# A change to a kernel

A Trainium2 kernel in Tile. Each change is traced through the code before it is run; then its result is given, and at the end why.

## The inputs

From the reference program:

~~~python
kernel_name = 'mk_conv_preact_d2_conv_nchw16_601811'
def setup_inputs(seed: int = 0):
    np.random.seed(seed)
    _w = jnp.asarray
    def _rec_inputs():
        import jax
        import jax.numpy as jnp
        _gk = jax.random.key(seed)
        x = -0.0003929 + 0.9999 * jax.random.normal(jax.random.fold_in(_gk, 1), (16, 16, 256, 256), jnp.float32)
        return x
    x = _rec_inputs()
    def _L0_conv_setup():
        import jax, jax.numpy as jnp
        import numpy as np
        K_SIZE = 3
        PAD = K_SIZE // 2
        def _diag_L(n, k):
            half = k // 2
            d = np.zeros(n, dtype=np.float32)
            d[:half] = 1.0
            d[n - half:] = 1.0
            if 2 * half < k:
                d[half] = 1.0
            return d
        def _circular_pad(w, H, W, k, p):
            w = jnp.roll(jnp.pad(jnp.flip(w, -1), ((0, 0), (0, 0), (0, 0), (0, W - k))), -p, axis=-1)
            w = jnp.roll(jnp.pad(jnp.flip(w, -2), ((0, 0), (0, 0), (0, H - k), (0, 0))), -p, axis=-2)
            return w
        key = jax.random.key(seed)
        kx, kw = jax.random.split(key)
        x = jax.random.normal(kx, (16, 16, 256, 256), dtype=jnp.float32)
        weight = jax.random.normal(kw, (16, 16, 3, 3), dtype=jnp.float32) * (2.0 / (16 * 9)) ** 0.5
        return {'x': x, 'weight': weight}
    _L0_conv_all = _L0_conv_setup()
    _L0_conv_in = {k: v for k, v in _L0_conv_all.items() if k in ('weight', )}
    del _L0_conv_all
    def _L1_conv_setup():
        import jax, jax.numpy as jnp
        import numpy as np
        TWO_PI = 2.0 * np.pi
        def _fftfreq(n, d):
            k = (jnp.arange(n) + n // 2) % n - n // 2
            return k.astype(jnp.float32) / (n * d)
        key = jax.random.key(seed)
        ks = jax.random.split(key, 7)
        B, Cin, Cout, Ny, Nx, M1, M2 = (16, 16, 16, 256, 256, 4, 4)
        scale = 1.0 / (Cin * Cout)
        def crand(k, shape):
            kr, ki = jax.random.split(k)
            return (scale * jax.random.uniform(kr, shape) + 1j * scale * jax.random.uniform(ki, shape)).astype(jnp.complex64)
        x = jax.random.normal(ks[0], (B, Cin, Ny, Nx), dtype=jnp.float32)
        ty = jnp.arange(Ny, dtype=jnp.float32).reshape(1, Ny)
        tx = jnp.arange(Nx, dtype=jnp.float32).reshape(1, Nx)
        weights_pole1 = crand(ks[1], (Cin, Cout, M1))
        weights_pole2 = crand(ks[2], (Cin, Cout, M2))
        weights_residue = crand(ks[3], (Cin, Cout, M1, M2))
        return {'x': x, 'ty': ty, 'tx': tx, 'weights_pole1': weights_pole1, 'weights_pole2': weights_pole2, 'weights_residue': weights_residue}
    _L1_conv_all = _L1_conv_setup()
    _L1_conv_in = {k: v for k, v in _L1_conv_all.items() if k in ('ty', 'tx', 'weights_pole1', 'weights_pole2', 'weights_residue', )}
    del _L1_conv_all
    return {
        "x": x,
        "L0_conv_weight": _L0_conv_in["weight"],
        "L1_conv_ty": _L1_conv_in["ty"],
        "L1_conv_tx": _L1_conv_in["tx"],
        "L1_conv_weights_pole1": _L1_conv_in["weights_pole1"],
        "L1_conv_weights_pole2": _L1_conv_in["weights_pole2"],
        "L1_conv_weights_residue": _L1_conv_in["weights_residue"],
    }
~~~

## The kernel

This version passes the check below. Parts that the changes do not touch are left out, as marked.

~~~python
from contextlib import ExitStack
import numpy as np
import concourse.bass as bass
import concourse.tile as tile
from concourse import mybir
from concourse._compat import with_exitstack
FP = mybir.dt.float32
AF = mybir.ActivationFunctionType
ALU = mybir.AluOpType
AX = mybir.AxisListType
PSUM = bass.MemoryType.PSUM
DRAM = bass.MemoryType.DRAM
B = 16
C = 16
N = 256
P = 128
PI = float(np.pi)
@with_exitstack
def conv_then_laplace_kernel(ctx: ExitStack, tc: tile.TileContext, a: dict, out: bass.AP):
    nc = tc.nc
    x = a["x"]
    cp = ctx.enter_context(tc.tile_pool(name="const", bufs=1))
    dp = ctx.enter_context(tc.tile_pool(name="scratch", bufs=1, space=DRAM))
    def load_consts():
        for t, src in later_loads:
            nc.sync.dma_start(out=t, in_=src)
    later_loads = []
    def const(name, shape):
        t = cp.tile(shape, FP, name=name, tag=name)
        later_loads.append((t, a[name]))
        return t
    cols = const("cols", [P, 24])
    kmask = const("kmask", [P, C])
    fold2 = const("fold2", [P, 2, 64])
    o2 = cp.tile([P, B, 2, 16], FP, name="o2", tag="o2")
    proj = cp.tile([P, 2, B, 16, 2], FP, name="proj", tag="proj")
    jmat = cp.tile([P, 3, P], FP, name="jmat", tag="jmat")
    def pitched(name, rows, row, *split):
        t = dp.tile([P, rows * (row + 256) + 1024], FP, name=name, tag=name)
        t = t[:, 0 : rows * (row + 256)].rearrange("p (r n) -> p r n", r=rows)[:, :, 0:row]
        return t.rearrange("p r (i j n) -> p r i j n", i=split[0], j=split[1]) if split else t
    vD = []
    for b in range(B // 4):
        t = dp.tile([P, C, 8 * N + 256], FP, name=f"vD{b}", tag=f"vD{b}")
        vD.append(t[:, :, 0 : 8 * N].rearrange("p c (b h x) -> p c b h x", b=4, h=2))
    aD = pitched("aD", 2 * C, N * B)
    yD = pitched("yD", 2 * C, N * B, 4, 4)
    cD = dp.tile([P, 4, 8, N], FP, name="cD", tag="cD")
    hD = dp.tile([7, 2, 16, C * C * 4], FP, name="hD", tag="hD")
    eD = [dp.tile([n, P, C, 2, P], FP, name=f"eD{n}", tag=f"eD{n}") for n in (2, 1)]
    def omega(o, k, d):
        nc.vector.tensor_scalar(o, k, d, 2.0 * PI, ALU.mult, ALU.mult)
    step = cp.tile([P, 2, 2], FP, name="step", tag="step")
    rd = cp.tile([P, 2], FP, name="rd", tag="rd")
    later_loads.append((step[:, 0], a["ty"][:, 0:2].to_broadcast([P, 2])))
    later_loads.append((step[:, 1], a["tx"][:, 0:2].to_broadcast([P, 2])))
    def inverse_steps():
        nc.vector.tensor_tensor(rd, step[:, :, 1], step[:, :, 0], ALU.subtract)
        nc.vector.tensor_scalar(rd, rd, float(N), None, ALU.mult)
        nc.vector.reciprocal(rd, rd)
    ptab = ExitStack()
    tp = ptab.enter_context(tc.tile_pool(name="tables", bufs=1))
    vmr = tp.tile([P, 2, B, C], FP, name="vmr", tag="vmr")
    tabE = tp.tile([P, C + 1, P], FP, name="tabE", tag="tabE")
    tabO = tp.tile([P, C + 1, P], FP, name="tabO", tag="tabO")
    hB = tp.tile([P, 2, C, P], FP, name="hB", tag="hB")
    coef = [tp.tile([P, C, 4, 4, 2], FP, name=f"coef{j}", tag=f"coef{j}") for j in range(2)]
    later_loads.append((tabE[:, 0], a["trig"][:, 0]))
    later_loads.append((tabO[:, C], a["trig"][:, 1]))
    p1 = ExitStack()
    wp = p1.enter_context(tc.tile_pool(name="conv_w", bufs=1))
    xp = p1.enter_context(tc.tile_pool(name="xt", bufs=5))
    vp = p1.enter_context(tc.tile_pool(name="v_pair", bufs=3))
    fp = p1.enter_context(tc.tile_pool(name="v_far", bufs=2))
    jp = p1.enter_context(tc.tile_pool(name="junk", bufs=1))
    sp = p1.enter_context(tc.tile_pool(name="stats", bufs=2))
    sw = p1.enter_context(tc.tile_pool(name="setup", bufs=1))
    pc = p1.enter_context(tc.tile_pool(name="p_conv", bufs=6, space=PSUM))
    pst = p1.enter_context(tc.tile_pool(name="p_stat", bufs=1, space=PSUM))
    psu = p1.enter_context(tc.tile_pool(name="p_setup", bufs=1, space=PSUM))
    p1.enter_context(tc.manual_schedule())
    PARTS = range(0, 19, 2)
    def load_part(t, b, h, i, j):
        nc.sync.dma_start(
            out=t[:, i:j].rearrange("p (n r) x -> p n (r x)", r=2),
            in_=x[b][:, 8 * h + i // 2 : 8 * h + j // 2, 0 : 2 * (N + 2)],
        )
    def load_x(b, h):
        t = xp.tile([P, 18, N + 2], FP, name="xt", tag="xt")
        for i, j in zip(PARTS, PARTS[1:]):
            load_part(t, b, h, i, j)
        return t
    halves = {0: [load_x(0, 0), load_x(0, 1)]}
    def load1(name, shape, pool=wp):
        t = pool.tile(shape, FP, name=name, tag=name)
        nc.sync.dma_start(out=t, in_=a[name])
        return t
    wband = load1("wband", [P, 2, 3, 32], tp)
    imask = load1("imask", [P, 2, 3, 32], tp)
    g128 = load1("g128", [P, P], tp)
    m16 = load1("m16", [P, C], tp)
    pick = load1("pick", [P, P])
    own = m16[:, 0:C:2]
    load_consts()
    halves[1] = [load_x(1, h) for h in range(2)]
    nc.sync.dma_start(out=jmat, in_=a["jmat"])
    ones = tp.tile([P, P], FP, name="ones", tag="ones")
    nc.vector.memset(ones, 1.0)
    tiny = wp.tile([P, 8], FP, name="tiny", tag="tiny")
    nc.vector.memset(tiny, 1e-5)
    wsum = wp.tile([P, 2, 4, 32], FP, name="wsum", tag="xe")[:, 0]
    taps = wp.tile([P, 8], FP, name="taps", tag="taps")
    def sum_taps():
        nc.vector.tensor_reduce(wsum[:, 0], wband.rearrange("p h t m -> p m (h t)"), AX.X, ALU.add)
        nc.vector.tensor_scalar(wsum[:, 0], wsum[:, 0], 0.25, None, ALU.mult)
        for c in range(1, 4):
            nc.vector.tensor_copy(wsum[:, c], wsum[:, 0])
        ps = pst.tile([P, 512], FP, name="ps_stat", tag="ps_stat")
        nc.tensor.matmul(
            ps[:, 0:8], lhsT=wsum.rearrange("p c m -> p (c m)"), rhs=own, start=True, stop=True
        )
        nc.vector.tensor_scalar(taps, ps[:, 0:8], 16.0, None, ALU.mult)
    def newton(sd, var, tmp):
        st3 = nc.vector.scalar_tensor_tensor
        nc.vector.reciprocal(tmp, sd)
        st3(tmp, tmp, 0.5, var, ALU.mult, ALU.mult)
        st3(sd, sd, 0.5, tmp, ALU.mult, ALU.add)
    def x_stats(b):
        st = sp.tile([P, C, 6], FP, name="xst", tag="xst")
        def moments(j):
            r0 = 1 + 2 * (j % 8)
            nc.vector.bn_stats(st[:, j, :], halves[b][j // 8][:, r0 : r0 + 2, 1 : N + 1])
        for j in range(8):
            yield 36 - j, lambda: moments(j)
        for j in range(8, C):
            yield 25 - j // 2, lambda: moments(j)
        q = sp.tile([P, 80], FP, name="xq", tag="xq")
        both, sm, ss, var, sd, tmp, rs, nb = (
            q[:, 0:2], q[:, 2:18], *(q[:, 18 + 8 * j : 26 + 8 * j] for j in range(6))
        )
        mu = sm[:, 0:8]
        r, bias = q[:, 74:75], q[:, 75:76]
        each = wp.tile([P, 2, P], FP, name="xe", tag="xe")
        st3 = nc.vector.scalar_tensor_tensor
        def gather():
            nc.vector.bn_aggr(both, st)
            for j in range(2):
                st3(each[:, j], pick, both[:, j : j + 1], pick, ALU.mult, ALU.mult)
        yield 16, gather
        ps = []
        def spread():
            ps.append(pst.tile([P, 512], FP, name="ps_stat", tag="ps_stat"))
            nc.tensor.matmul(
                ps[0][:, 0:N],
                lhsT=ones,
                rhs=each.rearrange("p s k -> p (s k)"),
                start=True,
                stop=True,
            )
        yield 13, spread
        def variances():
            z = ps[0][:, 0:N].rearrange("p (s g m) -> p s g m", s=2, g=8)
            d, dd = (each[:, j].rearrange("p (g m) -> p g m", g=8) for j in range(2))
            nc.vector.tensor_reduce(sm.rearrange("p (s g) -> p s g", s=2), z, AX.X, ALU.add)
            total = mu.unsqueeze(2).to_broadcast([P, 8, 16])
            st3(d, total, -1 / 16, z[:, 0], ALU.mult, ALU.add)
            st3(dd, d, 1.0, d, ALU.mult, ALU.mult)
            nc.vector.tensor_reduce(ss, dd, AX.X, ALU.add)
            st3(ss, ss, 1.0, sm[:, 8:16], ALU.mult, ALU.add)
            st3(var, ss, 1 / 16, tiny, ALU.mult, ALU.add)
        yield 11, variances
        yield 8, lambda: nc.scalar.activation(sd, var, AF.Sqrt)
        wc = sp.tile([P, 2, 3, 32], FP, name="wc", tag="wc")
        def conv_weights():
            newton(sd, var, tmp)
            nc.vector.reciprocal(rs, sd)
            st3(tmp, rs, 16.0, own, ALU.mult, ALU.mult, accum_out=r)
            st3(
                wc.rearrange("p h t m -> p (h t m)"),
                wband.rearrange("p h t m -> p (h t m)"),
                r,
                imask.rearrange("p h t m -> p (h t m)"),
                ALU.mult,
                ALU.add,
            )
            st3(nb, mu, -1 / 16, rs, ALU.mult, ALU.mult)
            st3(tmp, nb, 1.0, taps, ALU.mult, ALU.mult, accum_out=bias)
            st3(tmp, mu, -1.0, own, ALU.mult, ALU.mult, accum_out=shift[:, b : b + 1])
            st3(shift2[:, b : b + 1], shift[:, b : b + 1], 1.0, shift[:, b : b + 1], ALU.mult, ALU.add)
            ready[b] = wc, bias
        yield 6, conv_weights
    sums = tp.tile([P, B, 12], FP, name="sums", tag="sums")
    shift = tp.tile([P, B], FP, name="shift", tag="shift")
    shift2 = tp.tile([P, B], FP, name="shift2", tag="shift2")
    def mirror(g, b, u, pair, hi):
        both, lo = pair[:, :, :, 0], pair[:, :, :, 1]
        nc.vector.scalar_tensor_tensor(
            both, lo, 1.0, hi, ALU.mult, ALU.add, accum_out=sums[:, b, u : u + 1]
        )
        nc.gpsimd.tensor_tensor(lo, lo, hi, ALU.subtract)
        folded.extend((g + 7 + k, b, u, pair, *divmod(k, 2)) for k in range(4))
        squared.append((g + 5, lambda: square(both, 4 + 2 * u, b, bias=shift2[:, b : b + 1])))
        squared.append((g + 7, lambda: square(lo, 5 + 2 * u, b)))
    def square(t, col, b, **by):
        junk = jp.tile([P, 4, N], FP, name="junk", tag="junk")
        nc.scalar.activation(
            junk,
            t.rearrange("p r j x -> p (r j) x"),
            AF.Square,
            accum_out=sums[:, b, col : col + 1],
            **by,
        )
    def conv(g):
        for c in range(4):
            for r in range(4):
                at = g if r < 2 else g - 3
                if not 0 <= at < 24 * B:
                    continue
                b, u, n = at // 24, at // 6 % 4, at % 6
                phase, tap = n // 3, n % 3
                if n == 0 and c == 0:
                    acc[r] = pc.tile([P, 2, N], FP, name="ps_conv", tag="ps_conv")
                q = 8 * (u % 2) + c + phase + (r < 2)
                rows = slice(32 * r, 32 * r + 32)
                nc.tensor.matmul(
                    acc[r][32 * c : 32 * c + 32],
                    lhsT=ready[b][0][rows, phase, tap],
                    rhs=halves[b][u // 2][rows, q : q + 5 : 4, 2 - tap : 2 - tap + N],
                    start=n == 0,
                    stop=n == 5,
                )
        for r in (0, 1) if g % 6 == 5 else (2, 3) if g % 6 == 2 else ():
            at = g if r < 2 else g - 3
            if not 0 <= at < 24 * B:
                continue
            b, u = at // 24, at // 6 % 4
            if r == 0:
                pair = vp.tile([P, 2, 2, 2, N], FP, name="pair", tag="pair")
                acc["v", 0] = pair, pair[:, :, :, 1]
            elif r == 2:
                far = fp.tile([P, 2, 2, N], FP, name="far", tag="far")
                acc["v", 1] = far, far
            to = acc["v", r // 2][1]
            nc.scalar.activation(to[:, r % 2], acc[r], AF.Identity, bias=ready[b][1])
            if r == 3:
                later.append((g + 2, lambda g=g, b=b, u=u, pair=acc["v", 0][0], hi=to: mirror(g, b, u, pair, hi)))
        while later and (later[0][0] <= g or g >= 24 * B + 2):
            later.pop(0)[1]()
        while squared and (squared[0][0] <= g or g >= 24 * B + 2):
            squared.pop(0)[1]()
        while folded and (folded[0][0] <= g or g >= 24 * B + 2):
            _, b, u, pair, r, t = folded.pop(0)
# ... lines 253 to 257 left out
    vs = tp.tile([P, 5, B], FP, name="vs", tag="vs")
    vrhs = tp.tile([P, 2, B, C], FP, name="vrhs", tag="vrhs")
    def v_stats(b0, b1, bank):
# ... lines 261 to 275 left out
        ps = bank()[:, 0:nb]
        nc.tensor.matmul(ps, lhsT=g128, rhs=mean, start=True, stop=True)
        yield
        nc.vector.tensor_copy(mu, ps)
# ... lines 280 to 292 left out
        ps = bank()[:, 0 : 2 * nb * C]
# ... lines 294 to 308 left out
    def make_poles():
        pz = sw.tile([P, 6 * 32, 16], FP, name="s_pz", tag="s_h")
# ... lines 311 to 315 left out
        top = sw.tile([P, 2], FP, name="s_top", tag="s_top")
# ... lines 317 to 344 left out
    def make_hat(side):
        hatT = wp.tile([P, 6 * N], FP, name="hatT", tag="hatT")
        hatT = hatT[:, 0 : 2 * N].rearrange("p (j e t) -> p j e t", j=2, e=2)
        nc.sync.dma_start(out=hatT, in_=a[f"hatT{side}"])
        om = sw.tile([P, 3], FP, name="s_kcol", tag="s_kcol")
# ... lines 350 to 353 left out
        for half in range(2):
            five = sw.tile([P, 6, n], FP, name="s_h", tag="s_h")
            pr, npi, m, sq, nb = tiles = [five[:, j] for j in range(5)]
            g, b2 = (sw.tile([P, n], FP, name=t, tag=t) for t in ("s_den0", "s_den1"))
# ... lines 358 to 398 left out
            for eo in range(2):
                hv = to[eo].rearrange("p i (m r) -> p i m r", r=2)[:, 8 * half : 8 * half + 8]
                for ri, parts in enumerate(((pr, sq), (npi, nb))):
                    def mm(ps, eo=eo, parts=parts):
                        for j, src in enumerate(parts):
                            nc.tensor.matmul(
                                ps, lhsT=hatT[:, j, eo], rhs=src, start=j == 0, stop=j == 1
                            )
                    def evict(ps, o=hv[:, :, :, ri]):
                        nc.scalar.copy(o, ps.rearrange("p (i m) -> p i m", i=8))
                    jobs.append((mm, evict, left))
            while left[0]:
                yield
    def make_coef():
        rs = sw.tile([P, C, 4, 2], FP, name="s_rs", tag="s_rs")
        nc.sync.dma_start(out=rs, in_=a["res_kq"])
        yield
        yield
        u = sw.tile([P, 4, C, 4], FP, name="s_u", tag="s_u")
        m0, m1 = cols[:, 0:1], cols[:, 1:2]
        rr, ri = rs[:, :, :, 0], rs[:, :, :, 1]
        nc.vector.tensor_scalar(u[:, 0], rr, m0, None, ALU.mult)
        nc.vector.tensor_scalar(u[:, 1], ri, m0, None, ALU.mult)
        nc.vector.tensor_scalar(u[:, 2], ri, m1, None, ALU.mult)
        nc.vector.tensor_scalar(u[:, 3], rr, m1, None, ALU.mult)
        nc.vector.tensor_tensor(u[:, 0], u[:, 0], u[:, 2], ALU.subtract)
        nc.vector.tensor_tensor(u[:, 1], u[:, 1], u[:, 3], ALU.add)
        nc.vector.tensor_scalar(u[:, 2], u[:, 1], -1.0, None, ALU.mult)
        for k in range(4):
            mk = cols[:, 12 + k : 13 + k]
            for part, s, src in ((0, 0, 0), (0, 1, 2), (1, 0, 1), (1, 1, 0)):
                nc.vector.tensor_scalar(coef[part][:, :, k, :, s], u[:, src], mk, None, ALU.mult)
        yield
    def make_c():
        space = wp.tile([P, 6 * N], FP, name="s_space", tag="hatT")
        om = space[:, 0:N]
        rk = space[:, N : N + 128].rearrange("p (k q r) -> p k q r", k=C, q=4)
        pk = space[:, N + 128 : N + 160].rearrange("p (k r) -> p k r", k=C)
        t1 = space[:, N + 160 : N + 224].rearrange("p (k q) -> p k q", k=C)
        z = space[:, 2 * N : 2 * N + 64].rearrange("p (j k) -> p j k", j=4)
        rc = space[:, 3 * N : 4 * N].rearrange("p (s k q r) -> p s k q r", s=2, k=C, q=4)
        nc.sync.dma_start(out=pk, in_=a["pole1_ip"])
        nc.sync.dma_start(out=rk, in_=a["res_ip"])
        nc.sync.dma_start(out=om, in_=a["kslot"].to_broadcast([P, N]))
        yield
        yield
        omega(om, om, rd[:, 0:1])
        npi, pr2, s0, tmp = (z[:, j] for j in range(4))
        m0, m1 = cols[:, 0:1], cols[:, 1:2]
        rr, ri = rk[:, :, :, 0], rk[:, :, :, 1]
        nc.vector.tensor_scalar(t1, ri, m1, 0.5, ALU.mult, ALU.mult)
        nc.vector.tensor_scalar(rc[:, 0, :, :, 0], rr, m0, 0.5, ALU.mult, ALU.mult)
        nc.vector.tensor_tensor(rc[:, 0, :, :, 0], rc[:, 0, :, :, 0], t1, ALU.subtract)
        nc.vector.tensor_scalar(t1, rr, m1, 0.5, ALU.mult, ALU.mult)
        nc.vector.tensor_scalar(rc[:, 0, :, :, 1], ri, m0, 0.5, ALU.mult, ALU.mult)
        nc.vector.tensor_tensor(rc[:, 0, :, :, 1], rc[:, 0, :, :, 1], t1, ALU.add)
        nc.vector.tensor_copy(rc[:, 1, :, :, 0], rc[:, 0, :, :, 0])
        nc.vector.tensor_scalar(rc[:, 1, :, :, 1], rc[:, 0, :, :, 1], -1.0, None, ALU.mult)
        nm1 = sw.tile([P, 1], FP, name="s_nm1", tag="s_nm1")
        nc.vector.tensor_scalar(nm1, m1, -1.0, None, ALU.mult)
        nc.vector.tensor_scalar(npi, pk[:, :, 1], -1.0, None, ALU.mult)
        nc.vector.tensor_tensor(pr2, pk[:, :, 0], pk[:, :, 0], ALU.mult)
        nc.vector.tensor_scalar(s0, pk[:, :, 0], m0, -1.0, ALU.mult, ALU.mult)
        nc.vector.tensor_scalar(tmp, npi, nm1, None, ALU.mult)
        nc.vector.tensor_tensor(s0, s0, tmp, ALU.add)
        yield
        yield
        left = []
        parts = sw.tile([P, 6, 2 * N], FP, name="s_parts", tag="s_h")
        for k0 in range(0, C, 2):
            while len(left) > 1 and left[-2][0]:
                yield
            at = k0 // 2 % 2
            den = sw.tile([P, 2, N], FP, name="s_cden", tag=f"s_den{at}")
            num = parts[:, at].rearrange("p (j n) -> p j n", j=2)
            for j in range(2):
                k = k0 + j
                nc.gpsimd.tensor_scalar(den[:, j], om, npi[:, k : k + 1], None, ALU.add)
                nc.gpsimd.tensor_tensor(den[:, j], den[:, j], den[:, j], ALU.mult)
                nc.gpsimd.tensor_scalar(den[:, j], den[:, j], pr2[:, k : k + 1], None, ALU.add)
                nc.gpsimd.tensor_scalar(num[:, j], om, nm1, s0[:, k : k + 1], ALU.mult, ALU.add)
                yield
                yield
            yield
            nc.vector.reciprocal(den[:, 0], den[:, 0])
            w = parts[:, 2 + at].rearrange(
                "p (o a s i m) -> p o a s i m", o=2, a=4, s=2, i=4
            )
            for odd in range(2):
                for st in range(2):
                    nc.gpsimd.tensor_tensor(
                        w[:, odd, :, st],
                        kmask.rearrange("p (a b) -> p a b", a=4)
                        .unsqueeze(3)
                        .to_broadcast([P, 4, 4, 8]),
                        rc[:, st, k0 + odd]
                        .rearrange("p a b -> p (a b)")
                        .unsqueeze(1)
                        .unsqueeze(1)
                        .to_broadcast([P, 4, 4, 8]),
                        ALU.mult,
                    )
            yield
            yield
            nc.vector.reciprocal(den[:, 1], den[:, 1])
            yield
            yield
            nc.gpsimd.tensor_tensor(num, num, den, ALU.mult)
            yield
            yield
            while left and left[-1][0]:
                yield
            left.append([2])
            c4 = parts[:, 4:6].rearrange("p a (i n) -> p (a i) n", i=2)
            for i0 in range(0, 4, 2):
                def mm(ps, i0=i0, num=num, w=w):
                    ps = ps.rearrange("p (i n) -> p i n", i=2)
                    for ii in range(2):
                        for odd in range(2):
                            halves_of = num[:, odd].rearrange("p (h n) -> p h n", h=2)
                            for st in range(2):
                                at = 64 * odd + 32 * st
                                nc.tensor.matmul(
                                    ps[at : at + 32, ii].rearrange("p (h n) -> p h n", h=2),
                                    lhsT=w[:, odd, i0 + ii, st].rearrange("p i m -> p (i m)"),
                                    rhs=halves_of[:, ::-1] if st else halves_of,
                                    start=True,
                                    stop=True,
                                )
                def evict(ps, i0=i0, c4=c4, k0=k0):
                    c = c4[:, i0 : i0 + 2]
                    ps = ps.rearrange("p (i n) -> p i n", i=2)
                    nc.scalar.copy(c, ps)
                    for odd in range(2):
                        rows = slice(64 * odd + 32, 64 * odd + 64)
                        nc.scalar.copy(c[rows, :, 0:N:P], ps[rows, :, P::-P])
                    if i0:
                        nc.sync.dma_start(out=cD[:, :, k0 // 2], in_=c4)
                jobs.append((mm, evict, left[-1]))
        while left[-1][0]:
            yield
    def chain(*gens):
        for gen in gens:
            yield from gen
    ready, acc, later, folded, squared, jobs = {}, {}, [], [], [], []
    for j, (_, piece) in enumerate(x_stats(0)):
        if j == 8:
            sum_taps()
        if j == 15:
            inverse_steps()
        piece()
    at_step = {}
    for b in range(1, B):
        at_step.setdefault(max(0, 24 * b - 38), []).append((b, x_stats(b)))
    going = []
    tables = chain(make_coef(), make_poles(), make_hat(0), make_hat(1), make_c())
    evicted = []
    def run_jobs(g, banks):
        for bank in banks:
            if jobs:
                mm, evict, left = jobs.pop(0)
                ps = bank.tile([P, 512], FP, name="ps_setup", tag=tags[bank])
                mm(ps)
                evicted.append((g + 1, lambda ps=ps, evict=evict: evict(ps), left))
        while evicted and evicted[0][0] <= g:
            _, evict, left = evicted.pop(0)
            evict()
            left[0] -= 1
    tags = {psu: "ps_setup", pst: "ps_stat"}
    slots = {11: (psu,), 3: (psu, pst), 19: (psu, pst)}
    early = v_stats(0, B - 4, lambda: pst.tile([P, 512], FP, name="ps_stat", tag="ps_stat"))
    for g in range(24 * B + 3):
        conv(g)
        past = g - 24 * (B - 4)
        if past in (12, 17, 20, 25, 28, 31):
            next(early, None)
        b, n = divmod(g, 24)
        if b + 2 < B and n % 12 > 2:
            h, k = n // 12, n % 12 - 3
            if k == 0:
                halves.setdefault(b + 2, []).append(
                    xp.tile([P, 18, N + 2], FP, name="xt", tag="xt")
                )
            load_part(halves[b + 2][h], b + 2, h, PARTS[k], PARTS[k + 1])
        for b, gen in at_step.get(g, ()):
            going.append([b, gen, next(gen)])
        for it in list(going):
            while it[2] is not None and g >= 24 * it[0] - it[2][0]:
                it[2][1]()
                it[2] = next(it[1], None)
            if it[2] is None:
                going.remove(it)
        run_jobs(g, (psu,) if n in slots and 12 <= past <= 31 else slots.get(n, ()))
        next(tables, None)
    for g in range(24 * B + 3, 48 * B):
        run_jobs(g, (psu, pst))
        if next(tables, "end") == "end" and not jobs and not evicted:
            break
    p1.close()
    p1 = ExitStack()
    def pool(stage, name, bufs=1, **kw):
        return stage.enter_context(tc.tile_pool(name=name, bufs=bufs, reuse_waits="tile", **kw))
    sp = pool(p1, "fold_y", 3)
    f1 = pool(p1, "fold_1")
    fp = pool(p1, "fold_2", 2)
    lp = pool(p1, "lines", 2)
    a0 = pool(p1, "spec_even")
    kp = pool(p1, "between")
    a1 = pool(p1, "spec_odd")
    kpp = pool(p1, "sines", 3)
    prp = pool(p1, "prod", 2)
    bp = pool(p1, "b_const")
    u0 = pool(p1, "u0")
    pa = pool(p1, "p_y", 3, space=PSUM)
    px = pool(p1, "p_x", 4, space=PSUM)
    pd = pool(p1, "p_d", space=PSUM)
    p1.enter_context(tc.manual_schedule())
    kp.tile([P, 1024], FP, name="between", tag="between")
    sgn = bp.tile([P, 2], FP, name="sgn", tag="sgn")
    m, n = cols[:, 16:17], cols[:, 17:18]
    def load_v(i, b0, eng=nc.sync):
        s = sp.tile([P, 4, 2, N], FP, name="s", tag="s")
        for j in range(0, 4, 2):
            eng.dma_start(out=s[:, j : j + 2], in_=vD[b0 // 4][:, i, j : j + 2])
        return s.rearrange("p b h x -> p h b x")
    def fold(i, b0, s):
        vf = f1.tile([P, 2, 2, 4, P], FP, name="vf", tag="vf")
        lo, hi = s[:, :, :, 0:P], s[:, :, :, N - 1 : P - 1 : -1]
        for j in range(4):
            nc.vector.scalar_tensor_tensor(
                vf[:, 0, 0, j], lo[:, 0, j], vmr[:, 1, b0 + j, i : i + 1], hi[:, 0, j], ALU.add, ALU.add
            )
        nc.vector.tensor_tensor(vf[:, 0, 1], lo[:, 1], hi[:, 1], ALU.add)
        vq = fp.tile([P, 2, 2, 4, 2, 64], FP, name="vq", tag="vq")
        def again(xo, eng):
            lo, hi = vf[:, xo, :, :, 0:64], vf[:, xo, :, :, P - 1 : 63 : -1]
            eng.tensor_tensor(vq[:, xo, :, :, 0], lo, hi, ALU.add)
            eng.tensor_tensor(vq[:, xo, :, :, 1], lo, hi, ALU.subtract)
        again(0, nc.vector)
        nc.vector.tensor_tensor(vf[:, 1], lo, hi, ALU.subtract)
        again(1, nc.gpsimd)
        return vq.rearrange("p e o b h x -> p e o b (h x)")
    def lines(i, b0, vf, t, j):
        for xo in range(2):
            ps = pa.tile([P, 512], FP, name="ps_y", tag="ps_y")
            nc.tensor.matmul(
                ps[:, 0:N],
                lhsT=vf[:, xo, 0, j],
                rhs=tabE[:, 0 : i + 2 : i + 1],
                start=True,
                stop=False,
                skip_group_check=True,
            )
            nc.tensor.matmul(
                ps[:, P : P + N],
                lhsT=vf[:, xo, 1, j],
                rhs=tabO[:, i : C + 1 : C - i],
                start=False,
                stop=True,
                skip_group_check=True,
            )
            nc.scalar.activation(
                t[:, xo, j].rearrange("p l n -> p (l n)"),
                ps[:, 0:384],
                AF.Copy,
                scale=vmr[:, 0, b0 + j, i : i + 1],
            )
    def columns(i, b0, t, spec, psd):
        for kq in range(4):
            rows = slice(32 * kq, 32 * kq + 32)
            for xo in range(2):
                nc.tensor.matmul(
                    psd[rows, b0 : b0 + 4],
                    lhsT=hB[:, xo, i, rows],
                    rhs=t[:, xo, :, 1, rows],
                    start=xo == 0,
                    stop=xo == 1,
                )
        pairs = []
        for j in range(0, 4, 2):
            ps = [px.tile([P, 2, 2, P], FP, name="ps_x", tag="ps_x") for _ in range(2)]
            for h in range(2):
                rows = slice(64 * h, 64 * h + 64)
                for xo in range(2):
# ... lines 683 to 689 left out
                    )
            pairs.append((j, *(z.rearrange("p b t f -> p t f b") for z in ps)))
        lo, hi = slice(0, P), slice(P, N)
        st = nc.vector.scalar_tensor_tensor
        qs = []
        for j, even, odd in pairs:
            q = kpp.tile([P, 2, P, 2], FP, name="q", tag="q")
            nc.scalar.copy(q, odd)
            qs.append(q)
        for (j, even, odd), q in zip(pairs, qs):
            bs = slice(b0 + j, b0 + j + 2)
# ... lines 701 to 703 left out
            st(spec[:, 1, hi, bs], even[:, 1], n, q[:, 0], ALU.mult, ALU.subtract)
        return pairs, qs
    def first_slots(b0, spec, pairs, qs):
        flat = spec.rearrange("p r f b -> p (r f) b")
        for (j, even, odd), q in zip(pairs, qs):
            bs = slice(b0 + j, b0 + j + 2)
            nc.vector.tensor_copy(flat[:, 0:385:384, bs], even[:, :, 0])
            nc.gpsimd.tensor_tensor(
                flat[:, 256:127:-128, bs],
                q[:, :, 0],
                sgn.unsqueeze(2).to_broadcast([P, 2, 2]),
                ALU.mult,
            )
    def project(i, psd):
        for part in range(2):
            cf = coef[part][:, i].rearrange("p k q s -> p (k q s)")
            cf = cf.unsqueeze(1).to_broadcast([P, B, 32])
            ac = proj[:, part].rearrange("p b m s -> p b (m s)")
            if i == 0:
                nc.vector.tensor_tensor(ac, psd, cf, ALU.mult)
            else:
                pr = prp.tile([P, B, 32], FP, name="pr", tag="pr")
                nc.vector.tensor_tensor(pr, psd, cf, ALU.mult)
                nc.gpsimd.tensor_tensor(ac, ac, pr, ALU.add)
# ... lines 728 to 731 left out
    p2k = kp.tile([P, 32, 2], FP, name="p2k", tag="p2k")
    nc.sync.dma_start(out=p2k, in_=a["pole2_k"])
    omg = kp.tile([P, 33, 4], FP, name="kgrp", tag="kgrp")
    nc.sync.dma_start(out=omg, in_=a["kgrp"])
    mcol = kp.tile([P, 11], FP, name="mcol", tag="mcol")
# ... lines 737 to 741 left out
    prU = kp.tile([P, 4, 32], FP, name="prU", tag="prU")
    pims = kp.tile([P, 32], FP, name="pims", tag="pims")
    def first_constants():
        omega(omg, omg, rd[:, 1:2])
        nc.vector.tensor_scalar(pims, p2k[:, :, 1], sset, None, ALU.mult)
        nc.vector.tensor_tensor(prU[:, 0], p2k[:, :, 0], p2k[:, :, 0], ALU.mult)
        nc.vector.tensor_scalar(prU[:, 1], p2k[:, :, 0], m0, -1.0, ALU.mult, ALU.mult)
        nc.vector.tensor_scalar(prU[:, 2], p2k[:, :, 0], m1, -1.0, ALU.mult, ALU.mult)
    def weights(g):
        shape = [P, 32, 4]
        u = up["u" if g else "u0"].tile([P, 4, 32, 4], FP, name="u", tag="u")
# ... lines 753 to 767 left out
        v = up["v"].tile([P, 32, 2, 4], FP, name="v", tag="v")
# ... lines 769 to 772 left out
        wt = wp.tile([P, 4, 8, 32], FP, name="w", tag="w")
        v2 = v.rearrange("p a r s -> p a (r s)")
        w4 = wt.rearrange("p a k (i m) -> p (a k) i m", i=4)
        if g == 0:
            for i in range(4):
                nc.scalar.activation(w4[:, :, i], v2, AF.Copy, scale=m4[:, i : i + 1])
            return wt
        full = [P, 32, 4, 8]
        nc.gpsimd.tensor_tensor(
# ... lines 782 to 785 left out
        )
        return wt
    loaded = {u: load_v(*units[u], nc.sync if u else nc.gpsimd) for u in range(3)}
    vq = fold(*units[0], loaded.pop(0))
    nc.vector.memset(sgn[:, 0:1], -1.0)
    nc.vector.memset(sgn[:, 1:2], 1.0)
    rest = v_stats(B - 4, B, lambda: pa.tile([P, 512], FP, name="ps_y", tag="ps_y"))
    last, first_weights = None, weights(0)
    for u in range(len(units) + 1):
        at = units[u] if u < len(units) else None
        if at is not None:
            now = vq
            t = lp.tile([P, 2, 4, 3, P], FP, name="t", tag="t")
# ... lines 799 to 806 left out
        if last is not None:
            i, b0 = last[:2]
            if b0 == 0:
                spec = (a0, a1)[i % 2].tile([P, 2, N, B], FP, name="spec", tag="spec")
                psd = pd.tile([P, B, 32], FP, name="psd", tag="psd")
# ... lines 812 to 833 left out
    a0 = pool(p2, "abd0")
    wp = pool(p2, "w", 2)
    ep = pool(p2, "exps")
    up["u"] = pool(p2, "u")
    a1 = pool(p2, "abd2")
    zp = pool(p2, "between")
    tp = pool(p2, "ct")
    a2 = pool(p2, "abd3")
    g1 = pool(p2, "sg1")
    pg = pool(p2, "p_s", 4, space=PSUM)
    pm = pool(p2, "p_mix", 4, space=PSUM)
    def new_sg(g):
        return (g0, g1)[g % 2].tile([P, N, 2 * C], FP, name="sg", tag="sg")
    pair = a0.tile([P, 4, 4, 2, 16, B], FP, name="abd01", tag="abd01")
    abd = [pair[:, :, :, j] for j in range(2)] + [
        z.tile([P, 4, 4, 16, B], FP, name=f"abd{j}", tag=f"abd{j}") for j, z in ((2, a1), (3, a2))
    ]
    zp.tile([P, 384], FP, name="between", tag="between")
    ct = tp.tile([P, 4, 8, N], FP, name="ct", tag="ct")
    nc.sync.dma_start(out=ct, in_=cD)
    def next_step(steps, w):
        try:
            next(steps)
        except StopIteration as e:
            return e.value
        return w
    def at_once(steps):
        while True:
            try:
                next(steps)
            except StopIteration as e:
                return e.value
    def sums(n, w):
        ps = [pg.tile([P, 2, N], FP, name="ps_s", tag="ps_s") for _ in range(2)]
        for q in range(2):
            for iq in range(4):
                for odd in range(2):
# ... lines 871 to 877 left out
                    )
        return ps
    swap = [p ^ 4 for p in range(32)]
    def spread(n, *pairs):
        for odd in range(2):
            for to, src in pairs:
                k = 4 * n + 2 * odd
                nc.scalar.activation(to[..., k : k + 2], src[odd], AF.Copy, scale=nsgn)
            for to, src in pairs:
                k = 4 * n + 2 * (1 - odd)
                nc.vector.stream_shuffle(to[..., C + k : C + k + 2], src[1 - odd], swap)
    def first_sums():
# ... lines 890 to 895 left out
        other = up["u"].tile([P, 2, 2 * C], FP, name="other", tag="other")
# ... lines 897 to 911 left out
        for jq in range(2, 4):
            nc.gpsimd.memset(abd[jq], 0.0)
            load(0, jq)
        return sg, w1
    def finish_projections():
        for ro in range(2):
            ps = pm.tile([P, B, 16], FP, name="ps_o", tag="ps_mix")
            nc.tensor.matmul(ps, lhsT=jmat[:, 0], rhs=accs[:, ro], start=True, stop=False)
            nc.tensor.matmul(ps, lhsT=jmat[:, 2 - ro], rhs=accs[:, 1 - ro], start=False, stop=True)
            nc.vector.tensor_copy(o2[:, :, ro], ps)
    def load(g, jq, rows=range(4)):
        if jq == 0:
            return
        for s in rows:
            src = aD[4 * g + s].rearrange("r (c h n) -> r c h n", c=4, h=4)
# ... lines 927 to 935 left out
    def mix(n, sg, yt):
        ps = pm.tile([P, 4, 2, 4, B], FP, name="ps_mix", tag="ps_mix")
# ... lines 938 to 951 left out
        j0 = 4 * (n % 4)
        return yt[:, :, :, j0 : j0 + 4], ps.rearrange("p j o s b -> p o (s b) j")
    def store(g, jq, yt):
        for c in range(4):
            nc.sync.dma_start(
                out=yD[4 * g : 4 * g + 4, :, c, jq].rearrange("s k n -> k s n"),
                in_=yt[32 * c : 32 * c + 32, c % 2].rearrange("p (s b) j -> p s (b j)", s=4),
            )
# ... lines 960 to 962 left out
        at = yD[0]
# ... lines 964 to 975 left out
    def make_exps(which):
        pl = ep.tile([P, C, 2], FP, name="s_pl", tag="s_pl")
        nc.sync.dma_start(out=pl, in_=a[f"pole_e{which + 1}"])
        t = ep.tile([P, N], FP, name="s_t", tag="s_t")
        nc.sync.dma_start(out=t, in_=a[("ty", "tx")[which]].to_broadcast([P, N]))
        sign, phase, turns = (cols[:, 2 + 3 * which + j : 3 + 3 * which + j] for j in range(3))
        pim = ep.tile([P, C], FP, name="s_pim", tag="s_pim")
# ... lines 983 to 985 left out
        for q in range(8):
            th = ep.tile([P, 2, N], FP, name="s_th", tag="s_th")
            rn = ep.tile([P, 2, N], FP, name="s_rn", tag="s_rn")
            tmp = ep.tile([P, 2, N], FP, name="s_tmp", tag="s_tmp")
            ex = ep.tile([P, 2, N], FP, name="s_ex", tag="s_ex")
# ... lines 991 to 1028 left out
    accs = yp.tile([P, 2, B, 16], FP, name="accs", tag="yt")
# ... lines 1030 to 1033 left out
    for g in range(32):
# ... lines 1035 to 1037 left out
        for n in range(4):
            evict = sums(n, w_now) if ahead is not None else []
            yt = yp.tile([P, 2, 4 * B, 16], FP, name="yt", tag="yt")
# ... lines 1041 to 1075 left out
    et = ep.tile([P, C, 2, P], FP, name="et", tag="et")
    turned = eD[0].rearrange("o p k e t -> (o p) k e t")
    inv = kp.tile([P, 5, P], FP, name="inv", tag="inv")
# ... lines 1079 to 1082 left out
    def new_yk(k):
        return [(y0, y1)[k % 2].tile([P, 2, 8, B, 16], FP, name="yk", tag="yk") for _ in range(2)]
    def load_images(yk, b0, rows, eng):
        at = slice(16 * b0, 16 * b0 + 64)
        for r in range(2):
            eng.dma_start(
                out=yk[r][rows].rearrange("p h c b j -> p (h c) (b j)")[:, :, at],
                in_=yD[rows, C * r].rearrange("p c h n -> p (c h) n")[:, :, at],
            )
    def load_tables(k, eng=nc.gpsimd):
        eng.dma_start(out=et[:, k], in_=eD[1][0, :, k])
        ey = eyp.tile([P, 4, 2, P], FP, name="ey", tag="ey")
        for j in range(4):
            eng.dma_start(out=ey[:, j], in_=turned[P - 32 * j : 2 * P - 32 * j, k])
        return ey
    def at(k):
        return k // 4 * 4 + k % 2 * 2 + k // 2 % 2
    def load_quarter(k, n, yk):
        r, h = divmod(n, 2)
        nc.sync.dma_start(
            out=yk[r][:, h].rearrange("p c b j -> p (c b j)"),
            in_=yD[:, C * r + at(k), 2 * h : 2 * h + 2].rearrange("p c h n -> p (c h n)"),
        )
    def load_v(k, b0):
        vl = vp.tile([P, 4, 2, N], FP, name="vl", tag="vl")
        for j in range(0, 4, 2):
            nc.sync.dma_start(out=vl[:, j : j + 2], in_=vD[b0 // 4][:, k, j : j + 2])
        return vl
    def combine(b0, yk, step=4):
        u = up.tile([P, 4, 4, P], FP, name="u", tag="ud")
        for j in range(0, 4, step):
            combine_images(yk, slice(b0 + j, b0 + j + step), u[:, j : j + step])
        return u
    def combine_images(yk, bs, u):
        yr, zr, yi, zi = (yk[r][:, h, :, bs] for r in range(2) for h in range(2))
# ... lines 1118 to 1131 left out
    def transient_x(k, b0):
        ps_h = [pf.tile([P, 2, N], FP, name="ps_h", tag="ps_f")[:, 0] for _ in range(4)]
# ... lines 1134 to 1144 left out
        hs = hsp.tile([P, 4, N], FP, name="hs", tag="hs")
        for j in range(4):
            nc.scalar.copy(hs[:, j], ps_h[j])
        return hs
    def along_x(u):
        ps = pp.tile([P, 4, P], FP, name="ps_p", tag="ps_p")
        for n, (at, tab) in enumerate(((0, cx), (3, sx), (1, nsx), (2, cx))):
            nc.tensor.matmul(ps[:, at], lhsT=u[:, n], rhs=tab, start=True, stop=True)
        pt = hp.tile([P, 2, N], FP, name="pt", tag="pt")
        nc.scalar.copy(pt, ps.rearrange("p (e n) x -> p e (n x)", e=2))
        return pt
    def transient(ey, hs):
        ps = pf.tile([P, 2, N], FP, name="ps_f", tag="ps_f")
        for e in range(2):
            nc.tensor.matmul(
                ps[:, e], lhsT=ey[:, e], rhs=hs, start=e == 0, stop=False, skip_group_check=True
            )
        return ps
    def along_y(ey, hs, pt, r, ps=None):
        if ps is not None:
# ... lines 1165 to 1168 left out
        else:
            ps = pf.tile([P, 2, N], FP, name="ps_f", tag="ps_f")
# ... lines 1171 to 1173 left out
        q = qp.tile([P, 2, P], FP, name="q", tag="q")
# ... lines 1175 to 1177 left out
    def put_out(k, b0, r, vl):
        nc.vector.scalar_tensor_tensor(r, vl, 0.5, r, ALU.mult, ALU.add)
        ol = op.tile([P, 4, 2, N], FP, name="ol", tag="ol")
        nc.vector.tensor_tensor(ol[:, :, 0], r[:, :, 0], r[:, :, 1], ALU.add)
        nc.vector.tensor_tensor(ol[:, :, 1], r[:, :, 0], r[:, :, 1], ALU.subtract)
        for j in range(0, 4, 2):
            nc.sync.dma_start(out=out[k, b0 // 4, :, j : j + 2], in_=ol[:, j : j + 2])
# ... lines 1185 to 1193 left out
    def load_ahead(n):
        nonlocal y_next
        k, quarter = n // 4 + 1, n % 4
        if k < C:
            if quarter == 0:
                y_next = new_yk(k)
            load_quarter(k, quarter, y_next)
# ... lines 1201 to 1203 left out
    for n, (k, b0) in enumerate(units):
# ... lines 1205 to 1217 left out
        r = rp.tile([P, 4, 2, N], FP, name="r", tag="r")
# ... lines 1219 to 1229 left out
def _constants():
# ... lines 1231 to 1297 left out
    same_group = ci[:, None] // 2 == ci[None] // 2
    c["g128"] = same_group / 16.0
    k = np.arange(P)
    c["pick"] = p[:, None] == k % 16 // 2 * 16 + k // 16 * 2 + k % 2
    c["m16"] = (ci[:, None] // 2 == np.arange(C)[None] // 2) / 16.0
    jm = np.zeros((P, 3, P))
    same = p[:, None] // 2 == p[None] // 2
# ... lines 1305 to 1307 left out
    c["jmat"] = jm / (4 * N**2)
    return {n: np.ascontiguousarray(v, dtype=np.float32) for n, v in c.items()}
def _laid_out(x, L0_conv_weight, L1_conv_ty, L1_conv_tx, L1_conv_weights_pole1, L1_conv_weights_pole2, L1_conv_weights_residue):
    g = {"ty": np.asarray(L1_conv_ty), "tx": np.asarray(L1_conv_tx)}
# ... lines 1312 to 1327 left out
    def pairs(z):
        z = np.ascontiguousarray(z)
        return z.view(np.float32).reshape(z.shape + (2,))
    p1, p2, rs = (
        pairs(np.asarray(z))
# ... lines 1333 to 1343 left out
    g["pole_e2"] = np.repeat(p2.transpose(0, 2, 1, 3).reshape(64, C, 2), 2, 0)
    return {n: np.ascontiguousarray(v) for n, v in g.items()}
def kernel(**inputs):
    import concourse.bacc as bacc
# ... lines 1348 to 1350 left out
    for name, v in {**_laid_out(**inputs), **_constants()}.items():
        arrays[f"in_{name}"] = v
        args[name] = nc.dram_tensor(f"in_{name}", v.shape, mybir.dt.from_np(v.dtype), kind="ExternalInput").ap()
    out = nc.dram_tensor("out_y", (C, B // 4, P, 4, 2, N), FP, kind="ExternalOutput").ap()
# ... lines 1355 to 1357 left out
    y = r.results[0]["out_y"].transpose(1, 3, 0, 4, 2, 5).reshape(B, C, 2, P, N)
    return np.concatenate([y[:, :, 0], y[:, :, 1, ::-1]], 2)
~~~

## The check

Each version is built for the chip and then run in the instruction-level simulator with its race detector on. The run must end, and the outputs must be finite and agree with the reference within bounds. A version can fail by a data race, a semaphore race, a deadlock, NaN or inf, wrong values, a read of memory that it has not written, or a refusal by the build. The simulator fills memory that was never written with NaN and refuses most reads of bytes that still belong to an earlier tile. Tile gives a tile its slot at its first write; tiles of one tag take their slots in the order in which the code first writes them, while other ready work may be reordered; a deadlock over slots is found when the kernel is built.

## Change 1, to the kernel above

~~~diff
--- before.py
+++ after.py
@@ -90,17 +90,18 @@
         for i, j in zip(PARTS, PARTS[1:]):
             load_part(t, b, h, i, j)
         return t
-    halves = {0: [load_x(0, 0), load_x(0, 1)]}
+    halves = {0: [load_x(0, 0)]}
     def load1(name, shape, pool=wp):
         t = pool.tile(shape, FP, name=name, tag=name)
         nc.sync.dma_start(out=t, in_=a[name])
         return t
     wband = load1("wband", [P, 2, 3, 32], tp)
     imask = load1("imask", [P, 2, 3, 32], tp)
-    g128 = load1("g128", [P, P], tp)
     m16 = load1("m16", [P, C], tp)
     pick = load1("pick", [P, P])
     own = m16[:, 0:C:2]
+    halves[0].append(load_x(0, 1))
+    g128 = load1("g128", [P, P], tp)
     load_consts()
     halves[1] = [load_x(1, h) for h in range(2)]
     nc.sync.dma_start(out=jmat, in_=a["jmat"])
@@ -108,17 +109,19 @@
     nc.vector.memset(ones, 1.0)
     tiny = wp.tile([P, 8], FP, name="tiny", tag="tiny")
     nc.vector.memset(tiny, 1e-5)
-    wsum = wp.tile([P, 2, 4, 32], FP, name="wsum", tag="xe")[:, 0]
+    wsum = coef[0].rearrange("p i k q s -> p i (k q s)")[:, 0:4]
     taps = wp.tile([P, 8], FP, name="taps", tag="taps")
     def sum_taps():
         nc.vector.tensor_reduce(wsum[:, 0], wband.rearrange("p h t m -> p m (h t)"), AX.X, ALU.add)
         nc.vector.tensor_scalar(wsum[:, 0], wsum[:, 0], 0.25, None, ALU.mult)
         for c in range(1, 4):
             nc.vector.tensor_copy(wsum[:, c], wsum[:, 0])
-        ps = pst.tile([P, 512], FP, name="ps_stat", tag="ps_stat")
+        ps = psu.tile([P, 512], FP, name="ps_setup", tag="ps_setup")
         nc.tensor.matmul(
             ps[:, 0:8], lhsT=wsum.rearrange("p c m -> p (c m)"), rhs=own, start=True, stop=True
         )
+        return ps
+    def scale_taps(ps):
         nc.vector.tensor_scalar(taps, ps[:, 0:8], 16.0, None, ALU.mult)
     def newton(sd, var, tmp):
         st3 = nc.vector.scalar_tensor_tensor
@@ -542,11 +545,12 @@
             yield from gen
     ready, acc, later, folded, squared, jobs = {}, {}, [], [], [], []
     for j, (_, piece) in enumerate(x_stats(0)):
-        if j == 8:
-            sum_taps()
-        if j == 15:
-            inverse_steps()
+        if j == 18:
+            ps_taps = sum_taps()
+        if j == 20:
+            scale_taps(ps_taps)
         piece()
+    inverse_steps()
     at_step = {}
     for b in range(1, B):
         at_step.setdefault(max(0, 24 * b - 38), []).append((b, x_stats(b)))
~~~

### Trace

1. The diff, hunk by hunk.
   - `halves` starts with `load_x(0, 0)` only. `load_x(0, 1)` and the `g128` load move behind `wband`, `imask`, `m16`, `pick`. Tags `xt` (5 slots) and `g128`, sync queue.
   - `wsum` leaves `wp` tag `xe` and becomes a view of `coef[0]` in `tp`.
   - `sum_taps` takes its PSUM tile from `psu` tag `ps_setup` instead of `pst` tag `ps_stat`, and returns it. The scaling into `taps` becomes `scale_taps(ps)`.
   - In the first `x_stats(0)` loop, `sum_taps` moves from j = 8 to j = 18, `scale_taps` runs at j = 20, and `inverse_steps` moves behind the loop.

2. Loads. Do the `xt` tiles still come in the right order and under the right index? The first writes are now x(0,0), x(0,1), x(1,0), x(1,1), which is the same order among tiles of this tag, and four tiles fit in five slots. `halves[0].append(load_x(0, 1))` runs before `halves[1] = ...` and before any `x_stats` piece. At j = 8, `halves[b][j // 8]` therefore finds index 1. The parts are 0:2, 2:4, …, 16:18, unchanged, so every row is filled. `g128` and `pick` have tags of their own with one slot. The printed reader of `g128` is a matmul in `v_stats`, reached through `early` in the main loop, far behind the load. `own` is a view of `m16`, which is loaded just above it. This closes.

3. The view for `wsum`. `coef[0]` has shape [128, 16, 4, 4, 2]. The rearrange `p i k q s -> p i (k q s)` gives [128, 16, 32], and `[:, 0:4]` gives [128, 4, 32], with steps 32 and 1 along the partition. The old view, `[:, 0]` of [128, 2, 4, 32], had the same shape and steps. `wsum[:, 0]` is [128, 32], which matches the reduction of `wband` over (h t) = 6. `wsum.rearrange("p c m -> p (c m)")` is 128 contiguous fp32, so the stationary operand is [128, 128] as before. Partition 0 is the start and SBUF the memory, so the Vector writes and the PE read are legal.

4. Who writes those bytes before the matmul reads them? Row 0 is written by `tensor_reduce`, then scaled in place by 0.25. Rows 1, 2 and 3 are written by `tensor_copy(wsum[:, c], wsum[:, 0])` for c = 1, 2, 3. All 128 columns are filled, so no unwritten byte reaches the PE. `coef[0]` has no loader: `later_loads` holds `cols`, `kmask`, `fold2`, the two `step` halves and the two `trig` slices.

5. Can the borrowed rows spoil the real coefficients? `make_coef` writes `coef[part][:, :, k, :, s]` for k = 0..3, and for each part both s = 0 and s = 1. That covers all 16·4·4·2 = 512 values of `coef[0]`, so nothing of `wsum` survives. These writes come from `next(tables, None)` in the main loop: the first trip loads `rs`, two further yields follow, and the Vector writes come later still. The overwrite must follow the taps matmul, which reads the same tile. Tile records that write-after-read on one tile object and generates the wait. `scale_taps` reads that matmul's result on Vector before the main loop even starts. The first printed reader of `coef` after that is `project` in the next stage. The suspicion closes on the third `yield` ordering and the tracked dependency.

6. Piece numbering. Eight yields for j in 0..7 and eight for 8..15 give loop indices 0 to 15. Then `gather` is 16, `spread` 17, `variances` 18, the Sqrt 19, `conv_weights` 20. The generator has 21 pieces, so both tests, 18 and 20, are met exactly once. `ps_taps` is bound at 18 and used at 20.

7. Is `taps` filled before it is read? The only printed reader is `st3(tmp, nb, 1.0, taps, ...)` in `conv_weights`. At j = 20 the loop calls `scale_taps(ps_taps)` before `piece()`, and both run on Vector. Every later image runs `conv_weights` after that. The factor 16.0 and columns 0:8 are unchanged, and `own` gives 8 columns, matching `ps[:, 0:8]`.

8. PSUM. The pools hold 6 + 1 + 1 = 8 banks, unchanged. At j = 17 `spread` writes the `ps_stat` bank; at 18 `sum_taps` writes the `ps_setup` bank. Could the PE write of the taps collide with `variances` reading `ps[0]`? The banks differ, and the Trainium skill's PSUM page places the collision within one bank and quadrant, so these two may overlap. Had the taps still used `pst`, a second `ps_stat` tile would have been requested while `variances` had yet to read the first; the move to `psu` is what avoids that.

9. Slot waits on `ps_setup`. The next tile of that tag is made in `run_jobs` in the main loop. It needs the taps tile's last reader, `scale_taps`, which is already ahead of it in Vector order and waits only for the taps matmul. That matmul waits on Vector's four kinds of fill instruction, which are issued before it, and on `m16`. No wait points forward. The matmul is a single group with `start=True, stop=True`, so bits left in the bank do not matter.

10. Tag `xe`. Formerly `wsum` and `each` shared its single slot. Now only `each` tiles use it, one per image; image 1 writes its copy after image 0's `variances`. `each` is 2·128 = 256 floats, the size the slot already had, so the space does not change.

11. Vector order around j = 18. The queue is `gather`, the taps fill, `variances`, then `scale_taps` and `conv_weights`. `variances` waits for the spread matmul, which waits for `gather`; ScalarE's Sqrt waits for `var`. `spread` is ahead of the taps matmul on the PE and does not depend on it. No cycle appears.

12. `inverse_steps`. It writes `rd` from `step`, loaded by `load_consts`. The printed readers are `omega(..., rd[:, 0:1])` in `make_c` and `rd[:, 1:2]` in `first_constants`. Parts of `make_hat` are left out, but all the table generators are advanced only in the main loop, after the call. `rd` is finished before any of them is issued.

13. Weighing. No step leaves an open fault. The riskiest new access is the use of `coef[0]` as the home of `wsum`; the full rewrite by `make_coef`, issued after `scale_taps` has consumed the matmul, closes it. The second is the order of `taps`, closed by `if j == 20: scale_taps(ps_taps)` standing before `piece()`. The sums are the same arithmetic on the same inputs, so the values should not move. The forecast is that this version passes.

Verdict before the run: it passes the check (chance of passing: 93 in 100).

### Result

The version passed the check.

## Why change 1 passed

A near version deadlocked:

~~~text
DeadlockException: Deadlock detected!
Tile wsum_181 (needed by I-212, InstTensorReduce from kernel.py::115) is waiting for a slot of tag 'xe' of pool 'conv_w' (bufs=1); all of that tag's slots are held by xe_206.
If the tiles on a line above must be live at the same time, raise bufs= for their tag or give some of them another tag.
  line 1359, in kernel: with tile.TileContext(nc) as tc:
~~~

From that version to this one:

~~~diff
--- before.py
+++ after.py
@@ -110,5 +110,5 @@
     tiny = wp.tile([P, 8], FP, name="tiny", tag="tiny")
     nc.vector.memset(tiny, 1e-5)
-    wsum = wp.tile([P, 2, 4, 32], FP, name="wsum", tag="xe")[:, 0]
+    wsum = coef[0].rearrange("p i k q s -> p i (k q s)")[:, 0:4]
     taps = wp.tile([P, 8], FP, name="taps", tag="taps")
     def sum_taps():
~~~

The easiest place to break was the home of `wsum` once `sum_taps` runs at j = 18, between `gather` and `variances`. `gather` (j = 16) has already written `each`, which holds the only slot of tag `xe`. `variances`, the piece run after `sum_taps` in the same trip, still reads and writes it through `d` and `dd`.

The line `wsum = coef[0].rearrange("p i k q s -> p i (k q s)")[:, 0:4]` takes `wsum` out of that tag. In the near version `wsum` still had `tag="xe"`. Its message says `wsum_181`, needed by I-212, an InstTensorReduce, waits for `xe` of `conv_w` (bufs=1), held by `xe_206`. That reduce stands ahead of `variances` on Vector under `manual_schedule()`, so the slot's release waits on work queued behind the waiter.

The rule is in the message and the setup: a slot goes by first write, and all slots were held. In the kernel before the change, `if j == 8: sum_taps()` put `wsum` first, and its matmul was issued before `gather`. The borrowed rows are safe: `make_coef` later writes every value of `coef[0]`, behind the taps matmul. The near version's build stopped, so nothing of it reaches a chip.

The trace in hindsight. The forecast was right. Steps 4, 5 and 10 carry it: all four rows of `wsum` are filled, `make_coef` overwrites them all, and `xe` is left to `each`. Step 10 looks only at the order of the `each` tiles and at the tag's space; it never says that `wsum` in `xe` at j = 18 would deadlock. Step 8 notes a second tile requested while the first is still to be read, but only for `ps_stat`.

Step 9 is false in "Vector's four kinds of fill instruction": there are three kinds, `tensor_reduce`, `tensor_scalar` and `tensor_copy`, in five instructions. The same step places the next `ps_setup` tile behind `scale_taps` "in Vector order"; that tile's first write is a matmul on the PE, issued by `run_jobs` in the main loop, after `scale_taps`. Its conclusion stands. Step 5 counts one `yield` too many: only two stand between the load of `rs` and the Vector writes of `make_coef`, and the third comes after those writes. The writes still come in the main loop, behind the taps matmul.

The result settles the doubt on slots at the build, and those on banks and the reuse of `coef[0]` for the simulator only. Step 12 touches left-out lines of `make_hat`, yet rests on the printed call order.

To carry over. When a setup piece is moved later in a manually scheduled kernel, check for each single-slot tag it first writes whether another tile of that tag is already written and still has accesses queued behind the moved piece.
